# A change to a kernel

A Trainium2 kernel in Tile. Each change is traced through the code before it is run; then its result is given, and at the end why.

## The inputs

From the reference program:

~~~python
kernel_name = 'mk_prb_d2_jaxref_r8_e03c52'
~~~

The reference program's inputs, by name, type and shape:

~~~text
L0_attn_x: float32 [8, 512, 128]
L0_attn_W_q: float32 [128, 128]
L0_attn_W_dkv: float32 [128, 32]
L0_attn_W_uk: float32 [32, 128]
L0_attn_W_uv: float32 [32, 128]
L0_attn_W_o: float32 [128, 128]
L0_attn_ln_gamma: float32 [32]
L0_attn_ln_beta: float32 [32]
L0_ffn_Wg: float32 [128, 8]
L0_ffn_bg: float32 [8]
L0_ffn_W1: float32 [8, 128, 512]
L0_ffn_b1: float32 [8, 512]
L0_ffn_W2: float32 [8, 512, 128]
L0_ffn_b2: float32 [8, 128]
L1_attn_cons_vec: float32 [16]
L1_attn_Wq: float32 [128, 128]
L1_attn_bq: float32 [128]
L1_attn_Wk: float32 [128, 128]
L1_attn_bk: float32 [128]
L1_attn_Wv: float32 [128, 128]
L1_attn_bv: float32 [128]
L1_attn_cg_W: float32 [128, 16]
L1_attn_cg_b: float32 [16]
L1_attn_am_W: float32 [16, 16]
L1_attn_am_b: float32 [16]
L1_attn_ca_Win: float32 [128, 384]
L1_attn_ca_bin: float32 [384]
L1_attn_ca_Wout: float32 [128, 128]
L1_attn_ca_bout: float32 [128]
L1_attn_mc_Win: float32 [128, 384]
L1_attn_mc_bin: float32 [384]
L1_attn_mc_Wout: float32 [128, 128]
L1_attn_mc_bout: float32 [128]
L1_attn_Wo: float32 [128, 128]
L1_attn_bo: float32 [128]
L1_ffn_w1_w: float32 [512, 128]
L1_ffn_w1_s: float32 [512]
L1_ffn_w2_w: float32 [512, 128]
L1_ffn_w2_s: float32 [512]
L1_ffn_h1_w: float32 [512, 512]
L1_ffn_h1_s: float32 [512]
L1_ffn_h2_w: float32 [512, 512]
L1_ffn_h2_s: float32 [512]
L1_ffn_w3_w: float32 [128, 512]
L1_ffn_w3_s: float32 [128]
~~~

## The kernel

This version passes the check below. Parts that the changes do not touch are left out, as marked.

~~~python
import heapq
import math
from contextlib import ExitStack
import concourse.bass as bass
import concourse.tile as tile
from concourse import mybir
from concourse.bass import ts
from concourse.masks import make_identity
from concourse._compat import with_exitstack
F32 = mybir.dt.float32
FR = mybir.dt.float32r
BF16 = mybir.dt.bfloat16
# ... lines 13 to 16 left out
AX = mybir.AxisListType
PSUM = bass.MemoryType.PSUM
DRAM = bass.MemoryType.DRAM
P = 128
D = 128
NB = 8
T = 512
NT = NB * T
CB = T // P
E = 8
# ... lines 27 to 29 left out
NEG = -1e30
# ... lines 31 to 33 left out
BLK = 256
NBLK = 2 * NT // BLK + E
NSL = NBLK * BLK // P
NCH = NT // P
NW = 2 * HID + 2 * NH * D
R8, R32 = 24, 96
# ... lines 40 to 45 left out
L1B = {"cao": (0, 128), "mcq": (128, 128), "mck": (256, 128), "mcv": (384, 128), "mco": (512, 128), "wo": (640, 128)}
L1B_N = 768
COLS = {
    "gamma": (0, 1), "beta": (1, 1), "bq": (2, 1), "bk": (3, 1), "cgb": (4, 1), "amb": (5, 1),
    "caq": (6, 1), "cak": (7, 1), "mcq": (8, 1), "mck": (9, 1), "bv": (10, 1), "cav": (11, 1), "mcv": (12, 1),
    "cao": (13, 1), "mco": (14, 1), "bo": (15, 1), "w3s": (16, 1),
    "w1s": (17, 4), "w2s": (21, 4), "h1s": (25, 4), "h2s": (29, 4), "b2": (33, 8), "b1": (41, 32),
}
# ... lines 54 to 60 stand in the diff
MOE, MOE_END = 0.0, S0 * 8 - 110
SM = (MOE_END - MOE) / NBLK
L1 = S0 * 8 + 4
FFN, S1F = L1 + 1.0, 123.0
MEND = S0 * 7 + 10
def part(t, where, name, i=None, n=None):
    at, size = where[name]
    if i is not None:
        at, size = at + i * n, n
    return t[..., at : at + size]
def f(ap):
    return ap.bitcast(F32)
class Kernel:
    def __init__(self, ctx, tc, a):
        self.ctx, self.tc, self.nc, self.a = ctx, tc, tc.nc, a
# ... lines 76 to 86 left out
    def pool(self, stack, name, bufs, space=None, side="left"):
        if space is None:
            return stack.enter_context(self.tc.tile_pool(name=name, bufs=bufs, side=side, reuse_waits="tile"))
        return stack.enter_context(self.tc.tile_pool(name=name, bufs=bufs, space=space))
    def name(self, s):
        self.n += 1
        return f"{s}_{self.n}"
    def ps(self, tag="p"):
        return self.pp.tile([P, T], F32, tag=tag, name=self.name(tag))
    def tmp(self, tag, bufs, shape=(P, T), dt=F32):
        return self.wk.tile(list(shape), dt, tag=tag, name=self.name(tag), bufs=bufs)
# ... lines 98 to 102 left out
    def split_psum(self, hi, lo, x, bias=None):
        nc = self.nc
        if bias is None:
            nc.scalar.copy(hi, x)
            nc.vector.tensor_tensor(lo, x, f(hi), ALU.subtract)
        else:
            nc.scalar.activation(hi, x, AF.Identity, bias=bias)
            nc.vector.scalar_tensor_tensor(lo, x, bias, f(hi), ALU.add, ALU.subtract)
# ... lines 111 to 121 left out
    def statistics(self, xs, bufs=2):
# ... lines 123 to 150 left out
    def normalise(self, xn, x, mv, r):
        for j in range(CB):
            self.nc.vector.tensor_scalar(
                xn[:, j, :], x[:, j, :], mv[:, j, 0:1], r[:, j : j + 1], ALU.subtract, ALU.mult
            )
    def flipped(self, ctx):
        t = self.ps()
        for c in range(CB):
            self.nc.tensor.transpose(t[:, ts(c, P)], ctx[:, c, :], self.ident)
        return t
    def scatter(self, hl, d, key):
        at = 0 if key else P
        self.nc.sync.dma_start(out=d[at : at + 2 * P].rearrange("(a p) n -> p a n", p=P), in_=f(hl))
        at = 2 * P if key else 0
        self.nc.sync.dma_start(out=d[at : at + P], in_=f(hl[:, 0, :]))
    def gather8(self, u, dq, dk):
        qk = self.tmp("qk", QK, (P, 2, 2, T), FR)
        q, k = dq.rearrange("(r h) n -> r h n", h=16), dk.rearrange("(r h) n -> r h n", h=16)
        for i in range(4):
            h = slice(8 * u + 2 * i, 8 * u + 2 * i + 2)
            self.nc.sync.dma_start(out=f(qk[32 * i : 32 * i + R8, 0]), in_=q[:, h])
            self.nc.sync.dma_start(out=f(qk[32 * i : 32 * i + R8 + 2, 1]), in_=k[:, h])
        return qk
    def gather32(self, u, dq, dk):
        qk = self.tmp("qk", QK, (P, 2, 2, T), FR)
        q, k = dq.rearrange("(r h) n -> r h n", h=4), dk.rearrange("(r h) n -> r h n", h=4)
        self.nc.sync.dma_start(out=f(qk[:R32, 0]), in_=q[:, 2 * u : 2 * u + 2])
        self.nc.sync.dma_start(out=f(qk[: R32 + 2, 1]), in_=k[:, 2 * u : 2 * u + 2])
# ... lines 179 to 194 stand in the diff
        jobs = []
        if causal:
            full = [[(3, g, 0)] for g in range(2)] + [[(2, g, 0), (0, g, 384)] for g in range(2)]
            full += [[(1, 0, 0), (1, 1, 256)]]
        else:
            full = [[(c, g, 0)] for c in range(CB) for g in range(2)]
        for blocks in full:
            jobs += [(i, blocks) for i in range(4)]
        for n, (i, blocks) in enumerate(jobs):
            yield t0 + (t1 - t0) * n / len(jobs)
            rows = slice(32 * i, 32 * i + R8)
            s = self.ps1.tile([P, T], F32, tag="s1", name=self.name("s1"))
            for c, g, at in blocks:
                nk = (c + 1) * P if causal else T
                nc.tensor.matmul(
                    s[:, at : at + nk], lhsT=qk[rows, 0, g, ts(c, P)], rhs=qk[rows, 1, g, :nk], start=True, stop=True
                )
            for c, g, at in blocks:
                most = mx[:, c, 4 * g + i : 4 * g + i + 1]
                if causal:
                    nk = (c + 1) * P
                    nc.vector.tensor_tensor_reduce(
                        self.masked[:, :nk], s[:, at : at + nk], self.mask[:, T - nk :], 1.0, 2 * NEG,
                        ALU.add, ALU.max, most,
# ... lines 219 to 240 stand in the diff
        if causal:
            jobs = [[(0, g, 0)] for g in range(2)] + [[(1, g, 0), (3, g, 384)] for g in range(2)]
            jobs += [[(2, 0, 0), (2, 1, 256)]]
        else:
            jobs = [[(c, g, 0)] for c in range(CB) for g in range(2)]
        first, last = jobs[0][0], jobs[-1][-1]
        step = (t1 - t0) / len(jobs)
        def weigh(blocks, pt):
            assert self.owner[0] == owner
            for c, g, at in blocks:
                q0 = c * P if causal else 0
                for i in range(4):
                    nc.tensor.matmul(
                        pv[32 * i : 32 * i + 32, q0:], lhsT=v[:, c, 4 * u + i, 23 * g : 23 * g + 32],
                        rhs=pt[:, i, at : at + T - q0], start=(c, g, at) == first, stop=(c, g, at) == last,
                    )
        before = None
        for n, blocks in enumerate(jobs):
            pt = None
            for i in range(4):
                yield t0 + step * (n + i / 4)
                if pt is None:
                    pt = self.tmp("pt", 2, (P, 4, T))
                rows = slice(32 * i, 32 * i + R8 + 2)
                s = self.ps2.tile([P, T], F32, tag="s2", name=self.name("s2"))
                for c, g, at in blocks:
                    q0 = c * P if causal else 0
                    nc.tensor.matmul(
                        s[:, at : at + T - q0], lhsT=qk[rows, 1, g, ts(c, P)], rhs=qk[rows, 0, g, q0:],
                        start=True, stop=True,
                    )
                nc.scalar.activation(pt[:, i, :], s, AF.Exp, scale=scale)
                if i == 2 and before is not None:
                    weigh(*before)
            if causal:
                for c, g, at in blocks:
                    d = pt[:, :, at : at + P]
                    nc.gpsimd.affine_select(
                        out=d, in_=d, compare_op=ALU.is_ge, fill=0.0, base=0,
                        pattern=[[0, 4], [1, P]], channel_multiplier=-1,
                    )
            before = (blocks, pt)
# ... lines 283 to 318 stand in the diff
        yield t
        t = self.ps()
# ... lines 321 to 345 stand in the diff
        tv = tv.rearrange("p c (i g d) -> p c i g d", g=2, d=8)
        for g in range(2):
            self.nc.scalar.copy(v[:, c0 : c0 + n, :, 32 * g : 32 * g + 8], tv[:, :, :, g, :])
    def build(self):
        nc, a = self.nc, self.a
        const = self.pool(self.ctx, "const", 1)
        self.wk = self.pool(self.ctx, "wk", 2)
        self.ps1 = self.pool(self.ctx, "ps1", 2, PSUM)
        self.ps2 = self.pool(self.ctx, "ps2", 2, PSUM)
        self.pp = self.pool(self.ctx, "pp", 1, PSUM)
        self.ppv = self.pool(self.ctx, "ppv", 1, PSUM)
# ... lines 357 to 369 stand in the diff
        nc.scalar.dma_start(out=self.cols, in_=a["cols"])
        self.bg = const.tile([P, E], F32, name="bg")
        nc.scalar.dma_start(out=self.bg, in_=a["bg"].to_broadcast([P, E]))
        self.before = const.tile([P, E, E], F32, name="before")
        nc.gpsimd.memset(self.before, 1.0)
        nc.gpsimd.affine_select(
            out=self.before, in_=self.before, compare_op=ALU.is_gt, fill=0.0, base=0,
            pattern=[[1, E], [-1, E]], channel_multiplier=0,
        )
        self.dq = [dram.tile([R8 * 16, T], F32, name=f"dq{i}") for i in range(2)]
        self.dk = [dram.tile([(R8 + 2) * 16, T], F32, name=f"dk{i}") for i in range(2)]
        self.dq32 = [dram.tile([R32 * 4, T], F32, name=f"dq32{i}") for i in range(2)]
        self.dk32 = [dram.tile([(R32 + 2) * 4, T], F32, name=f"dk32{i}") for i in range(2)]
        self.xn = dram.tile([NT, D], F32, name="xn")
        self.wd = dram.tile([E * P, NW + NH + 1], F32, name="wd")
# ... lines 385 to 390 stand in the diff
            [self.weights()]
            + [self.l0_route(b) for b in range(NB)]
            + [self.l0_plan(), self.l0_experts()]
            + [s for b in range(NB) for s in self.l0_streams(b)]
            + [s for b in range(NB) for s in self.l1_streams(b)]
        )
    def weights(self):
        with ExitStack() as left, ExitStack() as right:
            yield -3000
            self.l1p = self.pool(left, "w1p", 1)
            self.lp = self.pool(right, "w0", 1, side="right")
            self.mp = self.pool(right, "moe", 2, side="right")
            self.wdg = self.lp.tile([P, 40], F32, name="wdg")
            self.nc.sync.dma_start(out=self.wdg, in_=self.a["wdg"])
            self.lat = self.lp.tile([P, NCH, LAT], F32, name="lat")
            self.best = self.lp.tile([P, NCH, E], F32, name="best")
            self.which = self.lp.tile([P, NCH, E], U32, name="which")
            yield ROUTE - 4
            self.l0_pools()
            yield ROUTE - 2
            self.constants()
            self.gates = self.l1p.tile([P, NCH, 2], F32, name="gates")
            self.slots = self.l1p.tile([P, NCH, 2], U32, name="slots")
            yield from self.l0_experts_pools()
            yield -30
            self.weight(self.wo0, self.a["wo0"])
            yield L1 - 130
            self.l1_pools()
            yield MEND
            right.close()
            yield from self.l1_ffn_pools(right)
# ... lines 422 to 427 stand in the diff
        nc.gpsimd.memset(self.v8[:, :, :, 40:41], 1.0)
        minus = self.tmp("t", 2)
        nc.vector.memset(minus[:32], -1.0)
        for i in range(2):
            nc.sync.dma_start(out=self.dk[i][R8 * 16 :], in_=minus[:32])
            nc.sync.dma_start(out=self.dk32[i][R32 * 4 :], in_=minus[:8])
    def l0_pools(self):
        nc, a = self.nc, self.a
        self.w0 = self.lp.tile([P, 2, L0W_N], FR, name="w0")
        self.weight(self.w0, a["l0w"])
        self.k0 = self.lp.tile([P, L0K_N], FR, name="k0")
# ... lines 439 to 442 left out
        nc.vector.tensor_tensor(self.k0[64:96], t[64:96, :L0K_N], f(self.k0[64:96]), ALU.subtract)
        self.rope = self.lp.tile([P, 2, T], F32, name="rope")
        nc.scalar.dma_start(out=self.rope, in_=a["rope"].rearrange("s p t -> p s t"))
    def l0_experts_pools(self):
        nc, a = self.nc, self.a
        for e in range(E):
            yield WEIGHTS + 5 * e
            we = self.mp.tile([P, NW + NH + 1], F32, tag="we", name=self.name("we"), bufs=3)
# ... lines 451 to 456 left out
            nc.gpsimd.tensor_copy(we[:, NW + NH :], self.col("b2", e))
            yield WEIGHTS + 5 * e + 8
            for n in range(2):
                nc.scalar.copy(wv[:, n, 0].bitcast(FR), wv[:, n, 1])
                nc.gpsimd.tensor_tensor(wv[:, n, 1].bitcast(FR), wv[:, n, 1], wv[:, n, 0], ALU.subtract)
            nc.gpsimd.dma_start(out=self.wd[e * P : (e + 1) * P], in_=we)
    def l0_streams(self, b):
        return [self.l0_prepare(b)] + [self.l0_unit(b, u) for u in range(2)] + [
            self.l0_softmax(b, u) for u in range(2)] + [self.l0_sum(b)]
    def l0_route(self, b):
        nc = self.nc
# ... lines 468 to 474 stand in the diff
        if b % 2 == 0:
            self.done["stats", b] = mv, r, _ = *self.statistics([x, self.done["xin", b + 1]], NB // 2), 0
            self.done["stats", b + 1] = mv, r, CB
        yield t0
        mv, r, i = self.done.pop(("stats", b))
        xn = self.mp.tile([P, CB, D], F32, tag="hi", name=self.name("xrow"), bufs=3)
        self.normalise(xn, x, mv[:, i : i + CB], r[:, i : i + CB])
        nc.sync.dma_start(out=self.xn[b * T : (b + 1) * T].rearrange("(c p) d -> p c d", p=P), in_=xn)
        t = self.ps2.tile([P, T], F32, tag="s2", name=self.name("s2"))
        for j in range(CB):
            nc.tensor.transpose(t[:, ts(j, P)], xn[:, j, :], self.ident)
        xt = self.mp.tile([P, T], F32, tag="xs", name=self.name("xt"), bufs=3)
        nc.scalar.copy(xt, t)
        if b == 0:
            self.done["x0", b] = xt
        yield t0 + SR
        t = self.ps("fy"[b % 2])
        tv = t[:, : CB * 40].rearrange("p (c n) -> p c n", n=40)
        for j in range(CB):
            nc.tensor.matmul(tv[:, j, :], lhsT=xt[:, ts(j, P)], rhs=self.wdg, start=True, stop=True)
        yield t0 + 2 * SR
        nc.vector.tensor_copy(self.lat[:, cs], tv[:, :, :LAT])
        lg = self.mp.tile([P, CB, E], F32, tag="lg", name=self.name("lg"))
        nc.vector.tensor_tensor(lg, tv[:, :, LAT:], self.bg.unsqueeze(1).to_broadcast([P, CB, E]), ALU.add)
# ... lines 499 to 502 left out
    def l0_plan(self):
        nc = self.nc
        vec, pool = nc.vector, nc.gpsimd
        def new(name, shape, dt=F32):
            return self.lp.tile([P] + list(shape), dt, name=name)
        def rising(name, n, step, base=0, per_row=0):
            t = new(name, (n,))
            pool.iota(
                t, pattern=[[step, n]], base=base, channel_multiplier=per_row, allow_small_or_imprecise_dtypes=True
            )
            return t
        yield ROUTE + 30
        rows, cols = rising("rows", P, 1), rising("cols80", NSL, P)
        blocks, fill = rising("blocks", NBLK, 1), rising("fill", NT // BLK, BLK)
        token = rising("token", NCH, P, -NT // 2, 1)
        own = rising("own", 1, 0, -P, 1)
        ones = new("ones", (P,), BF16)
        pool.memset(ones, 1.0)
        earlier = new("earlier", (P,), BF16)
        pool.affine_select(
            out=earlier, in_=ones, compare_op=ALU.is_gt, fill=0.0, base=0, pattern=[[1, P]], channel_multiplier=-1
        )
        sel = new("sel", (NCH + 1, E), BF16)
        pool.memset(sel[:, NCH:], 0.0)
# ... lines 527 to 534 stand in the diff
                blocks[:, :E].unsqueeze(1).to_broadcast([P, NCH, E]), ALU.is_equal,
            )
        vec.tensor_tensor(sel[:, :NCH], mark[:, 0], mark[:, 1], ALU.add)
        t = self.ps("f")
        pos = t[:, : (NCH + 1) * E].rearrange("p (c e) -> p c e", e=E)
        nc.tensor.matmul(
            t[:, : (NCH + 1) * E], lhsT=earlier, rhs=sel.rearrange("p c e -> p (c e)"), start=True, stop=False
        )
        for c in range(NCH):
            nc.tensor.matmul(
                pos[:, c + 1 :, :], lhsT=ones, rhs=sel[:, c : c + 1, :].to_broadcast([P, NCH - c, E]),
                start=False, stop=c == NCH - 1,
            )
        slot = new("slot", (NCH + 1, E))
        vec.tensor_copy(slot, pos)
        used = new("used", (E, NT // BLK))
        vec.tensor_tensor(
            used, slot[:, NCH, :].unsqueeze(2).to_broadcast([P, E, NT // BLK]),
            fill.unsqueeze(1).to_broadcast([P, E, NT // BLK]), ALU.is_gt,
        )
        size = new("size", (E,))
        vec.tensor_reduce(size, used, AX.X, ALU.add)
        below = new("below", (E, E))
        vec.tensor_tensor(below, self.before, size.unsqueeze(1).to_broadcast([P, E, E]), ALU.mult)
        first = new("first", (E,))
        vec.tensor_reduce(first, below, AX.X, ALU.add)
        slot = slot[:, :NCH]
# ... lines 562 to 565 left out
        slots = new("slots", (NCH, 2))
# ... lines 567 to 569 left out
        slots = slots.rearrange("p c k -> p (c k)")
# ... lines 571 to 615 left out
        total = new("total", (NCH,))
# ... lines 617 to 619 left out
    def l0_experts(self):
# ... lines 621 to 625 left out
            we = self.mp.tile([P, NW + NH + 1], FR, tag="we", name=self.name("we"), bufs=3)
            self.gathered(f(we), self.wd, self.experts[:, j : j + 1])
            xg = self.mp.tile([P, 2, D], F32, tag="xg", name=self.name("xg"))
# ... lines 629 to 645 left out
        step = SM / 2
        for n in range(2 * NBLK + LAG):
# ... lines 648 to 675 left out
            yield t0 + step * 0.5
            j, q = divmod(n - LAG, 2)
            we = fetched[j][0]
            if q == 0:
                y = self.ps("y")
            hi, lo = hs.pop(n - LAG)
            for i in range(2):
                at = 2 * HID + (2 * q + i) * D
                self.product(
                    y[:, :BLK], (we[:, at : at + D], we[:, at + HID : at + HID + D]),
                    (hi[:, ts(i, BLK)], lo[:, ts(i, BLK)]), start=q == 0 and i == 0, stop=q == 1 and i == 1,
# ... lines 687 to 689 left out
            yb = self.mp.tile([P, BLK], F32, tag="yb", name=self.name("yb"))
            nc.scalar.activation(yb, y[:, :BLK], AF.Identity, bias=f(we[:, NW + NH : NW + NH + 1]))
            yield t0 + step * 0.9
            t = self.ps()
            for i in range(2):
                nc.tensor.transpose(t[:, ts(i, P)], yb[:, ts(i, P)], self.ident)
            yt = self.mp.tile([P, 2, D], F32, tag="yt", name=self.name("yt"))
            nc.vector.tensor_copy(yt.rearrange("p a d -> p (a d)"), t[:, :BLK])
            nc.sync.dma_start(
                out=self.ys[j * BLK : (j + 1) * BLK].rearrange("(a p) d -> p a d", p=P), in_=yt
            )
            fetched.pop(j)
            turned.pop(j)
    def gathered(self, out, rows, index):
# ... lines 704 to 710 stand in the diff
            xt = self.tmp("xh", 2, dt=FR), self.tmp("xl", 2, dt=FR)
            self.split(*xt, x)
        else:
            yield t0 - 14
            x = self.tmp("xr", 2, (P, CB, D))
            nc.sync.dma_start(out=x, in_=self.xn[b * T : (b + 1) * T].rearrange("(c p) d -> p c d", p=P))
            yield t0 - 2
            xt = self.turned_rows(x)
            yield t0
# ... lines 720 to 729 stand in the diff
        yield tu
        qk = self.done.pop(("qk0", b, u))
        pv = yield from self.softmax8(qk, self.v8, (0, b), u, True, 1.0 / math.sqrt(8), tu, tu + U0)
# ... lines 733 to 739 stand in the diff
        t = self.flipped(ctx)
        hl = self.pair()
        self.split_psum(hl[:, 0, :], hl[:, 1, :], t)
        yield tu + U0 + 12
        t = self.ps()
        self.product(t, (self.wo0[:, 0], self.wo0[:, 1]), (hl[:, 0, :], hl[:, 1, :]))
        att = self.tmp("att", 1)
        nc.scalar.copy(att, t)
        self.done["att", b] = att
    def l0_sum(self, b):
        nc = self.nc
        t0 = S0 * b + S0
        yield t0 + 14
        x = self.tmp("xr", 2, (P, CB, D))
        nc.sync.dma_start(out=x, in_=self.a["x"].rearrange("(c p) d -> p c d", p=P)[:, ts(b, CB), :])
        yield t0 + 17
        att = self.done.pop(("att", b))
        t = self.ps()
        for j in range(CB):
            nc.tensor.transpose(t[:, ts(j, P)], att[:, ts(j, P)], self.ident)
        nc.vector.tensor_tensor(x, t.rearrange("p (c d) -> p c d", d=D), x, ALU.add)
        nc.sync.dma_start(out=self.x1[b].rearrange("(c p) d -> p c d", p=P), in_=x)
    def l0_latents(self, b, xt, t0):
        nc = self.nc
        lat = self.lat[:, ts(b, CB)]
        mv, r = self.statistics([lat])
        lc = self.tmp("lc", 1, (P, CB, LAT))
        nc.vector.tensor_tensor(lc, lat, mv[:, :, 0:1].to_broadcast([P, CB, LAT]), ALU.subtract)
        ln = self.tmp("ln", 1, (P, CB, 3, LAT))
        nc.vector.tensor_tensor(
            ln, lc.unsqueeze(2).to_broadcast([P, CB, 3, LAT]),
            r.unsqueeze(2).unsqueeze(3).to_broadcast([P, CB, 3, LAT]), ALU.mult,
        )
        yield t0 + 4
        p = self.ps()
# ... lines 775 to 778 left out
        p = self.ps()
# ... lines 780 to 783 left out
        t = self.ps()
        for j in range(CB):
            nc.tensor.transpose(t[:96, ts(j, P)], ln[:, j].rearrange("p a l -> p (a l)"), self.ident)
        full = self.tmp("t", 2)
        nc.scalar.activation(
# ... lines 789 to 795 stand in the diff
        p = self.ps()
        nc.tensor.matmul(p, lhsT=part(self.k0, L0K, "wuk")[:96], rhs=lst[:96], start=True, stop=True)
        c = self.turned(p, 0)
        yield t0 + 13
        p = self.ps()
        nc.tensor.matmul(p, lhsT=part(self.k0, L0K, "wuks")[:96], rhs=lst[:96], start=True, stop=True)
        self.rotated(c, p, self.dk[b % 2], True)
        yield S0 * b + 5
        t = self.ps()
        for j in range(CB):
            nc.tensor.matmul(
                t[:, ts(j, P)], lhsT=lst[:96, ts(j, P)], rhs=part(self.k0, L0K, "wuv")[:96], start=True, stop=True
            )
        self.values8(self.v8, t, 0, CB, 0, D)
        self.owner[0] = 0, b
    def turned(self, p, j):
        c = self.tmp(("tc", "ts")[j], 1)
        self.nc.vector.tensor_tensor(c, p, self.rope[:, j, :], ALU.mult)
        return c
    def rotated(self, c, p, d, key):
        r = self.turned(p, 1)
        self.nc.gpsimd.tensor_tensor(c, c, r, ALU.add)
        hl = self.pair()
        self.split(hl[:, 0, :], hl[:, 1, :], c)
        self.scatter(hl, d, key)
    def l1_pools(self):
        nc, a = self.nc, self.a
        wp = self.l1p
        self.la = wp.tile([P, 2, L1A_N], FR, name="l1a")
# ... lines 825 to 832 stand in the diff
        nc.vector.scalar_tensor_tensor(
            self.bias[:, 0:1], part(self.cols, COLS, "cao"), CAUSAL_W, t[:, 0:1], ALU.mult, ALU.add
        )
        nc.vector.tensor_scalar(self.bias[:, 1:2], part(self.cols, COLS, "mco"), META_W, None, ALU.mult)
        am = wp.tile([16, P + 1], F32, name="am")
        nc.sync.dma_start(out=am, in_=a["am"])
        p = self.ps()
        nc.tensor.matmul(p[:, 0:1], lhsT=am[:, :P], rhs=am[:, P : P + 1], start=True, stop=True)
        nc.vector.tensor_tensor(t[:, 1:2], p[:, 0:1], part(self.cols, COLS, "amb"), ALU.add)
        nc.vector.tensor_tensor(t[:, 1:2], t[:, 1:2], part(self.cols, COLS, "cgb"), ALU.add)
        nc.vector.tensor_scalar(self.bias[:, 2:3], t[:, 1:2], 0.5, None, ALU.mult)
    def l1_ffn_pools(self, st):
        nc, a = self.nc, self.a
        fp = self.pool(st, "ffn", 2, side="right")
        self.fp = fp
        def stage():
            return fp.tile([P, 2 * T], F32, tag="fh", name=self.name("stage"), bufs=5)
        self.f12 = fp.tile([P, 2, 2 * HID], FR, name="f12", bufs=1)
        self.weight(self.f12, a["f12"], stage())
        self.fh = []
        for n in ("h1", "h2"):
            w = fp.tile([P, 2, NH, HID], FR, name=n, tag=n, bufs=1)
# ... lines 855 to 859 left out
                )
            self.fh.append(w)
        self.f3 = fp.tile([P, 2, NH * D], FR, name="f3", bufs=1)
        self.weight(self.f3, a["w3"].rearrange("(c p) d -> p c d", p=P), stage())
# ... lines 864 to 871 stand in the diff
    def l1w(self, name, hl):
        return part(self.la, L1A, name)[:, hl] if name in L1A else part(self.lb, L1B, name)[:, hl]
    def col(self, name, i=0):
        return part(self.cols, COLS, name, i, 1)
    def projected(self, name, x):
        p = self.ps()
        self.product(p, (self.l1w(name, 0), self.l1w(name, 1)), x)
        return p
    def biased_rows(self, name, x, d, key):
        p = self.projected(name, x)
        hl = self.pair()
        self.split_psum(hl[:, 0, :], hl[:, 1, :], p, self.col(name))
        self.scatter(hl, d, key)
# ... lines 885 to 888 left out
    def l1_prepare(self, b):
        nc = self.nc
        t0 = L1 + S1 * b
# ... lines 892 to 894 left out
        yg = self.tmp("hl", 3, (P, 2 * CB, D))
# ... lines 896 to 904 left out
        xn = yield from self.normalised(x, t0 - 82)
        xt = self.turned_rows(xn)
        self.done["x1", b] = xt
# ... lines 908 to 910 left out
        nc.scalar.activation(mod, p, AF.Tanh, bias=self.bias[:, 2:3], scale=0.5)
        nc.vector.tensor_scalar(mod, mod, 1.0, None, ALU.add)
        yield t0 - 64
        p = self.projected("wq", xt)
        nc.vector.scalar_tensor_tensor(mod, p, self.col("bq"), mod, ALU.add, ALU.mult)
        hl = self.pair()
        self.split(hl[:, 0, :], hl[:, 1, :], mod)
        self.scatter(hl, self.dq[b % 2], False)
        yield t0 - 62
        p = self.projected("wk", xt)
        hl = self.pair()
        self.split_psum(hl[:, 0, :], hl[:, 1, :], p, self.col("bk"))
        self.scatter(hl, self.dk[b % 2], True)
        for c in range(0, CB, 2):
            yield t0 + 1.5 + c
            p = self.ps()
            for j in range(2):
                self.product(
                    p[:, ts(j, 2 * D)], (xt[0][:, ts(c + j, P)], xt[1][:, ts(c + j, P)]),
                    (self.l1w("v", 0), self.l1w("v", 1)),
                )
            self.values8(self.v8, p, c, 2, 0, 2 * D)
# ... lines 933 to 939 stand in the diff
        self.biased_rows("caq", xt, self.dq32[0], False)
        yield t0 + 38
# ... lines 942 to 951 stand in the diff
        yield tu
        qk = self.done.pop(("qk1", b, u))
        pv = yield from self.softmax8(qk, self.v8, (1, b), u, False, 0.5 / math.sqrt(8), tu, tu + 33)
# ... lines 955 to 961 stand in the diff
        p = self.flipped(ctx)
# ... lines 963 to 998 stand in the diff
            kept = self.fp.tile([P, T], F32, tag="kept", name=self.name("kept"), bufs=1)
            nc.vector.scalar_tensor_tensor(kept, p, CAUSAL_W, self.done.pop(("mixed", b)), ALU.mult, ALU.add)
            s = self.fp.tile([P, 2, T], FR, tag="summed", name=self.name("summed"), bufs=1)
            self.split(s[:, 0, :], s[:, 1, :], kept)
            nc.gpsimd.tensor_scalar(kept, kept, 1.0 - META_W, self.bias[:, 1:2], ALU.mult, ALU.add)
            self.done["summed", b] = s
            self.done["kept", b] = kept
            return
        kept = self.done.pop(("kept", b))
        nc.vector.scalar_tensor_tensor(kept, p, META_W, kept, ALU.mult, ALU.add)
        hl = self.pair()
        self.split(hl[:, 0, :], hl[:, 1, :], kept)
        yield tu + 22
        p = self.projected("wo", (hl[:, 0, :], hl[:, 1, :]))
        acc = self.tmp("acc", 2)
        nc.scalar.activation(acc, p, AF.Identity, bias=self.col("bo"))
        self.done["acc1", b] = acc
    def meta_prepare(self, b):
        nc = self.nc
        t1 = L1 + S1 * (b + 1)
        yield t1 + 9
        s = self.done["summed", b]
        sx = (s[:, 0, :], s[:, 1, :])
        self.biased_rows("mcq", sx, self.dq32[1], False)
        yield t1 + 11
        self.biased_rows("mck", sx, self.dk32[1], True)
        yield t1 + 13
        p = self.ps()
        for j in range(CB):
            self.product(
# ... lines 1029 to 1035 stand in the diff
        acc = self.done.pop(("acc1", b))
        nc.gpsimd.tensor_tensor(acc, acc, self.done.pop(("ffn", b)), ALU.add)
        x = self.tmp("xr", 2, (P, CB, D))
        nc.sync.dma_start(out=x, in_=self.x1[b].rearrange("(c p) d -> p c d", p=P))
        yield L1 + S1 * b + 117 + S1
        t = self.ps()
        for j in range(CB):
            nc.tensor.transpose(t[:, ts(j, P)], acc[:, ts(j, P)], self.ident)
        nc.vector.tensor_tensor(x, t.rearrange("p (c d) -> p c d", d=D), x, ALU.add)
        nc.sync.dma_start(out=self.a["out"].rearrange("(c p) d -> p c d", p=P)[:, ts(b, CB), :], in_=x)
    def l1_ffn(self, b):
        nc = self.nc
        t0 = FFN + S1F * b
        step = S1F / 12
        def halves():
            return self.fp.tile([P, 2, T], FR, tag="fh", name=self.name("fh"), bufs=5)
        yield t0
        xt = self.done.pop(("x1", b))
        h = []
        for c in range(NH):
            w = self.f12
            yield t0 + step * c / 2
            p = self.ps("f")
            self.product(p, (w[:, 0, ts(c, P)], w[:, 1, ts(c, P)]), xt)
            u = self.tmp("t", 2)
            nc.scalar.activation(u, p, AF.Tanh, scale=self.half[:, 0, c : c + 1])
            nc.vector.scalar_tensor_tensor(u, u, 1.0, p, ALU.add, ALU.mult)
# ... lines 1063 to 1066 left out
            hl = halves()
            self.split(hl[:, 0, :], hl[:, 1, :], u)
            h.append(hl)
        for n, s in enumerate(("h1s", "h2s")):
# ... lines 1071 to 1083 left out
            for c in range(NH):
                hl = halves()
# ... lines 1086 to 1095 left out
        nc.scalar.activation(acc, p, AF.Identity, scale=self.col("w3s"))
# ... lines 1097 to 1120 left out
        at, size = where[name]
# ... lines 1122 to 1191 left out
~~~

## The check

Each version is built for the chip and then run in the instruction-level simulator with its race detector on. The run must end, and the outputs must be finite and agree with the reference within bounds. A version can fail by a data race, a semaphore race, a deadlock, NaN or inf, wrong values, a read of memory that it has not written, or a refusal by the build. The simulator fills memory that was never written with NaN and refuses most reads of bytes that still belong to an earlier tile. Tile gives a tile its slot at its first write; tiles of one tag take their slots in the order in which the code first writes them, while other ready work may be reordered; a deadlock over slots is found when the kernel is built.

## Change 1, to the kernel above

~~~diff
--- before.py
+++ after.py
@@ -54,7 +54,7 @@
 COLS_N = 73
 S0, S1 = 60.0, 110.0
 U0 = S0 / 2
-QK = 4
+QK = 5
 LAG = 2
 ROUTE, SR = -100.0, 3.5
 WEIGHTS = -80.0
@@ -179,16 +179,19 @@
         return qk
     def shift_rows(self, mx, m, t1):
         nc = self.nc
-        mh = self.tmp("mh", 2, (P, CB, 2, m), FR)
-        nc.vector.tensor_copy(mh[:, :, 0, :], mx)
-        nc.vector.tensor_tensor(mh[:, :, 1, :], mx, f(mh[:, :, 0, :]), ALU.subtract)
+        mh = self.tmp("mh", 2, (P, CB, 2, m))
+        nc.vector.tensor_copy(mh[:, :, 0, :].bitcast(FR), mx)
+        nc.vector.tensor_tensor(mh[:, :, 1, :], mx, mh[:, :, 0, :], ALU.subtract)
         yield t1 + 2
+        n = CB * 2 * m
         t = self.ps()
-        for c in range(CB):
-            nc.tensor.transpose(t[: 2 * m, ts(c, P)], f(mh[:, c].rearrange("p a m -> p (a m)")), self.ident)
-        sh = self.tmp("sh", 1, (16, T), FR)
-        nc.scalar.copy(sh[: 2 * m], t[: 2 * m])
-        return sh
+        nc.tensor.transpose(t[:n, :P], mh.rearrange("p c a m -> p (c a m)"), self.ident)
+        sh = self.tmp("sh", 2, (64, P))
+        nc.scalar.copy(sh[:n], t[:n, :P])
+        d = self.ds[self.n_ds % len(self.ds)][:n]
+        self.n_ds += 1
+        nc.sync.dma_start(out=d, in_=sh[:n])
+        return d
     def shifts8(self, qk, causal, t0, t1):
         nc = self.nc
         mx = self.tmp("mx", 2, (P, CB, 8))
@@ -219,22 +222,28 @@
                     )
                 else:
                     nc.vector.tensor_reduce(most, s, AX.X, ALU.max)
-        sh = yield from self.shift_rows(mx, 8, t1)
-        for j in range(2):
+        d = yield from self.shift_rows(mx, 8, t1)
+        d = d.rearrange("(c a g i) q -> a i g c q", a=2, g=2, i=4)
+        for a in range(2):
             for g in range(2):
-                nc.sync.dma_start(out=f(qk[R8 + j :: 32, 0, g, :]), in_=f(sh[8 * j + 4 * g : 8 * j + 4 * g + 4]))
-    def shifts32(self, qk, t0, t1):
-        nc = self.nc
-        mx = self.tmp("mx", 2, (P, CB, 2))
-        for n in range(8):
-            yield t0 + (t1 - t0) * n / 8
-            c, g = n // 2, n % 2
+                nc.sync.dma_start(out=f(qk[R8 + a :: 32, 0, g, :]).rearrange("i (c q) -> i c q", c=CB), in_=d[a, :, g])
+    def shifts32(self, qks, t0, t1):
+        nc = self.nc
+        mx = self.tmp("mx", 2, (P, CB, 4))
+        for n in range(16):
+            yield t0 + (t1 - t0) * n / 16
+            c, h = n // 4, n % 4
             s = self.ps1.tile([P, T], F32, tag="s1", name=self.name("s1"))
-            nc.tensor.matmul(s, lhsT=qk[:R32, 0, g, ts(c, P)], rhs=qk[:R32, 1, g, :], start=True, stop=True)
-            nc.vector.tensor_reduce(mx[:, c, g : g + 1], s, AX.X, ALU.max)
-        sh = yield from self.shift_rows(mx, 2, t1)
-        for g in range(2):
-            nc.sync.dma_start(out=f(qk[R32 : R32 + 2, 0, g, :]), in_=f(sh[g : g + 3 : 2]))
+            qk = qks[h // 2]
+            nc.tensor.matmul(s, lhsT=qk[:R32, 0, h % 2, ts(c, P)], rhs=qk[:R32, 1, h % 2, :], start=True, stop=True)
+            nc.vector.tensor_reduce(mx[:, c, h : h + 1], s, AX.X, ALU.max)
+        d = yield from self.shift_rows(mx, 4, t1)
+        d = d.rearrange("(c a u g) q -> u g a c q", a=2, u=2, g=2)
+        for u in range(2):
+            for g in range(2):
+                nc.sync.dma_start(
+                    out=f(qks[u][R32 : R32 + 2, 0, g, :]).rearrange("a (c q) -> a c q", c=CB), in_=d[u, g]
+                )
     def softmax8(self, qk, v, owner, u, causal, scale, t0, t1):
         nc = self.nc
         pv = self.ppv.tile([P, T], F32, tag="pv", name=self.name("pv"))
@@ -283,36 +292,48 @@
         yield t1 + step / 2
         weigh(*before)
         return pv
-    def softmax32(self, qk, v, owner, u, scale, t0, t1):
+    def softmax32(self, qks, v, owner, scale, t0, t1):
         nc = self.nc
         pv = self.ppv.tile([P, T], F32, tag="pv", name=self.name("pv"))
-        step = (t1 - t0) / 8
-        def weigh(c, pt):
+        step = (t1 - t0) / 16
+        total = self.fp.tile([P, 4, T], F32, tag="total", name=self.name("total"), bufs=1)
+        def weigh(c, pt, before):
             assert self.owner[owner[0]] == owner[1:]
-            for g in range(2):
+            for h in range(4):
                 nc.tensor.matmul(
-                    pv[64 * g : 64 * g + 64, :], lhsT=v[:, c, 2 * u + g, :], rhs=pt[:, 2 * (c % 2) + g, :],
+                    pv[32 * h : 32 * h + 32, :], lhsT=v[:, c, h, :], rhs=pt[:, h, :],
                     start=c == 0, stop=c == CB - 1,
                 )
-        before = None
-        pt = None
+            if c > 0:
+                for h in range(4):
+                    nc.gpsimd.tensor_tensor(total[:, h], before[:, h] if c == 1 else total[:, h], pt[:, h], ALU.add)
+        pts = []
         for c in range(CB):
-            for g in range(2):
-                yield t0 + step * (2 * c + g)
-                if c % 2 == 0 and g == 0:
+            pt = None
+            for h in range(4):
+                yield t0 + step * (4 * c + h)
+                if pt is None:
                     pt = self.tmp("pt", 2, (P, 4, T))
                 s = self.ps2.tile([P, T], F32, tag="s2", name=self.name("s2"))
+                qk = qks[h // 2]
                 nc.tensor.matmul(
-                    s, lhsT=qk[: R32 + 2, 1, g, ts(c, P)], rhs=qk[: R32 + 2, 0, g, :], start=True, stop=True
+                    s, lhsT=qk[: R32 + 2, 1, h % 2, ts(c, P)], rhs=qk[: R32 + 2, 0, h % 2, :], start=True, stop=True
                 )
-                nc.scalar.activation(pt[:, 2 * (c % 2) + g, :], s, AF.Exp, scale=scale)
-            if before is not None:
-                weigh(*before)
-            before = (c, pt)
+                nc.scalar.activation(pt[:, h, :], s, AF.Exp, scale=scale)
+                if h == 1 and c > 0:
+                    weigh(c - 1, pts[-1], pts[-2] if c > 1 else None)
+            pts.append(pt)
         yield t1 + 1
-        weigh(*before)
-        return pv
-    def weighted(self, pv, ctx, u, wide, t):
+        weigh(CB - 1, pts[-1], pts[-2])
+        yield t1 + 5
+        sums = self.ps()
+        for h in range(4):
+            nc.tensor.matmul(sums[32 * h : 32 * h + 32, :], lhsT=self.ones, rhs=total[:, h], start=True, stop=True)
+        r = self.fp.tile([P, T], F32, tag="r32", name=self.name("r32"), bufs=1)
+        nc.vector.reciprocal(r, sums)
+        nc.vector.tensor_tensor(r, pv, r, ALU.mult)
+        return r
+    def weighted(self, pv, ctx, u, t):
         nc = self.nc
         pvs = self.tmp("pvs", 1)
         nc.scalar.copy(pvs, pv)
@@ -321,25 +342,16 @@
         for c in range(CB):
             nc.tensor.transpose(t[:, ts(c, P)], pvs[:, ts(c, P)], self.ident)
         out = ctx[:, :, 64 * u : 64 * u + 64]
-        if wide:
-            tv = t.rearrange("p (c i s) -> p (c i) s", c=CB, s=32)
-            r = self.tmp("r", 2, (P, 4 * CB, 2))
-            nc.vector.reciprocal(r, tv[:, :, 8:18:9])
-            tv = t.rearrange("p (c i s) -> p c i s", c=CB, s=32)
-            out = out.rearrange("p c (i g d) -> p c i g d", g=2, d=8)
-            rv = r.rearrange("p (c i) g -> p c i g", c=CB)
-            for g in range(2):
-                nc.vector.tensor_tensor(
-                    out[:, :, :, g, :], tv[:, :, :, 9 * g : 9 * g + 8],
-                    rv[:, :, :, g : g + 1].to_broadcast([P, CB, 4, 8]), ALU.mult,
-                )
-        else:
-            tv = t.rearrange("p (c g s) -> p c g s", c=CB, s=64)
-            r = self.tmp("r", 2, (P, CB, 2))
-            nc.vector.reciprocal(r, tv[:, :, :, 32])
+        tv = t.rearrange("p (c i s) -> p (c i) s", c=CB, s=32)
+        r = self.tmp("r", 2, (P, 4 * CB, 2))
+        nc.vector.reciprocal(r, tv[:, :, 8:18:9])
+        tv = t.rearrange("p (c i s) -> p c i s", c=CB, s=32)
+        out = out.rearrange("p c (i g d) -> p c i g d", g=2, d=8)
+        rv = r.rearrange("p (c i) g -> p c i g", c=CB)
+        for g in range(2):
             nc.vector.tensor_tensor(
-                out.rearrange("p c (g d) -> p c g d", d=32), tv[:, :, :, :32],
-                r.unsqueeze(3).to_broadcast([P, CB, 2, 32]), ALU.mult,
+                out[:, :, :, g, :], tv[:, :, :, 9 * g : 9 * g + 8],
+                rv[:, :, :, g : g + 1].to_broadcast([P, CB, 4, 8]), ALU.mult,
             )
     def values8(self, v, t, c0, n, at, width):
         tv = t.rearrange("p (c w) -> p c w", w=width)[:, :n, at : at + D]
@@ -357,13 +369,6 @@
         dram = self.pool(self.ctx, "dram", 1, DRAM)
         self.ident = const.tile([P, P], F32, name="ident")
         make_identity(nc, self.ident)
-        self.mask = const.tile([P, T], F32, name="mask")
-        nc.gpsimd.memset(self.mask, 0.0)
-        nc.gpsimd.affine_select(
-            out=self.mask[:, T - P :], in_=self.mask[:, T - P :], compare_op=ALU.is_ge, fill=NEG, base=0,
-            pattern=[[-1, P]], channel_multiplier=1,
-        )
-        self.masked = const.tile([P, T], BF16, name="masked")
         self.minus_half = const.tile([P, 2 * CB], F32, name="minus_half")
         nc.gpsimd.memset(self.minus_half, -0.5)
         self.cols = const.tile([P, COLS_N], F32, name="cols")
@@ -385,6 +390,8 @@
         self.ys = dram.tile([NBLK * BLK, D], F32, name="ys")
         self.x1 = [dram.tile([T, D], F32, name=f"x1_{b}") for b in range(NB)]
         self.wo0 = const.tile([P, 2, D], FR, name="wo0")
+        self.ds = [dram.tile([64, P], F32, name=f"ds{i}") for i in range(4)]
+        self.n_ds = 0
         self.done = {}
         self.owner = {}
         self.run(
@@ -422,6 +429,13 @@
             yield 1e9
     def constants(self):
         nc = self.nc
+        self.mask = self.lp.tile([P, T], F32, name="mask")
+        nc.gpsimd.memset(self.mask, 0.0)
+        nc.gpsimd.affine_select(
+            out=self.mask[:, T - P :], in_=self.mask[:, T - P :], compare_op=ALU.is_ge, fill=NEG, base=0,
+            pattern=[[-1, P]], channel_multiplier=1,
+        )
+        self.masked = self.lp.tile([P, T], BF16, name="masked")
         self.v8 = self.l1p.tile([P, CB, 8, 55], F32, name="v8")
         nc.gpsimd.memset(self.v8, 0.0)
         nc.gpsimd.memset(self.v8[:, :, :, 8:9], 1.0)
@@ -468,7 +482,7 @@
         t0 = ROUTE + SR * b
         cs = ts(b, CB)
         yield t0 - 2000
-        x = self.mp.tile([P, CB, D], F32, tag="xin", name=self.name("xin"), bufs=7)
+        x = self.mp.tile([P, CB, D], F32, tag="xin", name=self.name("xin"), bufs=6)
         nc.sync.dma_start(out=x, in_=self.a["x"].rearrange("(c p) d -> p c d", p=P)[:, cs, :])
         self.done["xin", b] = x
         yield ROUTE - 10 + b
@@ -527,8 +541,7 @@
         yield ROUTE + SR * (NB + 2)
         which = new("which2", (NCH, 2))
         vec.tensor_copy(which, self.which[:, :, :2])
-        two = new("two", (2, NCH, E))
-        mark = new("mark", (2, NCH, E))
+        two, mark = (self.mp.tile([P, 2, NCH, E], F32, tag="h", name=self.name("h")) for _ in range(2))
         for k in range(2):
             vec.tensor_tensor(
                 mark[:, k], which[:, :, k : k + 1].to_broadcast([P, NCH, E]),
@@ -704,7 +717,7 @@
         self.nc.gpsimd.indirect_dma_start(out, None, rows, bass.IndirectOffsetOnAxis(ap=index, axis=0))
     def l0_prepare(self, b):
         nc = self.nc
-        t0 = S0 * b - U0 - 16 - 20 if b else ROUTE + 7.5
+        t0 = S0 * b - U0 - 19 - 20 if b else ROUTE + 7.5
         if b == 0:
             yield t0
             x = self.done.pop(("x0", b))
@@ -720,10 +733,10 @@
         yield from self.l0_latents(b, xt, t0)
     def l0_unit(self, b, u):
         tu = S0 * b + U0 * u
-        yield tu - U0 - 16
+        yield tu - U0 - 19
         qk = self.gather8(u, self.dq[b % 2], self.dk[b % 2])
         self.done["qk0", b, u] = qk
-        yield from self.shifts8(qk, True, tu - U0 - 10, tu - 10)
+        yield from self.shifts8(qk, True, tu - U0 - 13, tu - 13)
     def l0_softmax(self, b, u):
         nc = self.nc
         tu = S0 * b + U0 * u
@@ -733,7 +746,7 @@
         if u == 0:
             self.done["ctx0", b] = self.tmp("ctx", 2, (P, CB, D))
         ctx = self.done["ctx0", b]
-        yield from self.weighted(pv, ctx, u, True, tu + U0 + 6)
+        yield from self.weighted(pv, ctx, u, tu + U0 + 6)
         if u == 0:
             return
         yield tu + U0 + 9
@@ -789,7 +802,7 @@
             full[:96], t[:96], AF.Identity,
             bias=part(self.cols, COLS, "beta")[:96], scale=part(self.cols, COLS, "gamma")[:96],
         )
-        lst = self.lp.tile([P, T], FR, tag="lst", name=self.name("lst"))
+        lst = self.lp.tile([P, T], FR, tag="lst", name=self.name("lst"), bufs=2)
         nc.vector.tensor_copy(lst[:96], full[:96])
         nc.vector.tensor_tensor(lst[32:64], full[32:64], f(lst[32:64]), ALU.subtract)
         yield t0 + 12
@@ -825,8 +838,7 @@
         for c0 in range(0, L1A_N, HID):
             n = min(HID, L1A_N - c0)
             self.weight(self.la[:, :, c0 : c0 + n], a["l1a"][:, c0 : c0 + n])
-        self.v32 = [wp.tile([P, CB, 4, 64], F32, name="v32c"), None]
-        nc.gpsimd.memset(self.v32[0], 1.0)
+        self.v32 = [wp.tile([P, CB, 4, 32], F32, name="v32c"), None]
         self.bias = wp.tile([P, 4], F32, name="bias")
         t = self.tmp("r", 2, (P, 2))
         nc.vector.tensor_scalar(t[:, 0:1], part(self.cols, COLS, "bv"), 1.0 - CAUSAL_W, None, ALU.mult)
@@ -864,8 +876,9 @@
         yield MEND + 2
         self.lb = fp.tile([P, 2, L1B_N], FR, name="l1b", bufs=1)
         self.weight(self.lb, a["l1b"], stage())
-        self.v32[1] = fp.tile([P, CB, 4, 64], F32, name="v32m", bufs=1)
-        nc.gpsimd.memset(self.v32[1], 1.0)
+        self.v32[1] = fp.tile([P, CB, 4, 32], F32, name="v32m", bufs=1)
+        self.ones = fp.tile([P, 32], F32, name="ones32", bufs=1)
+        nc.gpsimd.memset(self.ones, 1.0)
         self.half = fp.tile([P, 2, NH], F32, name="half", bufs=1)
         nc.vector.tensor_scalar(self.half[:, 0, :], part(self.cols, COLS, "w1s"), 0.5, None, ALU.mult)
         nc.vector.tensor_tensor(self.half[:, 1, :], self.half[:, 0, :], part(self.cols, COLS, "w2s"), ALU.mult)
@@ -933,7 +946,7 @@
             self.owner[0] = 1, b
             self.owner['c'] = (b,)
             nc.scalar.copy(
-                self.v32[0][:, c : c + 2, :, :32],
+                self.v32[0][:, c : c + 2],
                 p.rearrange("p (c w) -> p c w", c=2)[:, :, D:].rearrange("p c (h d) -> p c h d", d=32),
             )
         yield t0 + 36
@@ -942,10 +955,10 @@
         self.biased_rows("cak", xt, self.dk32[0], True)
     def l1_unit(self, b, u):
         tu = L1 + S1 * b + 33 * u
-        yield tu - 45
+        yield tu - 49
         qk = self.gather8(u, self.dq[b % 2], self.dk[b % 2])
         self.done["qk1", b, u] = qk
-        yield from self.shifts8(qk, False, tu - 40, tu - 8)
+        yield from self.shifts8(qk, False, tu - 43, tu - 11)
     def l1_softmax(self, b, u):
         nc = self.nc
         tu = L1 + S1 * b + 33 * u
@@ -955,7 +968,7 @@
         if u == 0:
             self.done["ctx1", b] = self.tmp("ctx", 2, (P, CB, D))
         ctx = self.done["ctx1", b]
-        yield from self.weighted(pv, ctx, u, True, tu + 39)
+        yield from self.weighted(pv, ctx, u, tu + 39)
         if u == 0:
             return
         yield tu + 43
@@ -963,36 +976,32 @@
         mixed = self.tmp("att", 1)
         nc.scalar.activation(mixed, p, AF.Identity, bias=self.bias[:, 0:1], scale=1.0 - CAUSAL_W)
         self.done["mixed", b] = mixed
-    def place32(self, kind, b, u):
-        t0 = L1 + S1 * b + 11 * u
+    def place32(self, kind, b):
+        t0 = L1 + S1 * b
         return t0 + 88 if kind == "c" else t0 + S1 + 66
     def streams32(self, kind, b):
-        return [self.unit32(kind, b, u) for u in range(2)] + [self.softmax_stream32(kind, b, u) for u in range(2)] + (
+        return [self.shifts_stream32(kind, b), self.softmax_stream32(kind, b)] + (
             [] if kind == "c" else [self.meta_prepare(b)])
-    def unit32(self, kind, b, u):
+    def shifts_stream32(self, kind, b):
         i = 0 if kind == "c" else 1
-        tu = self.place32(kind, b, u)
-        yield tu - 45
-        qk = self.gather32(u, self.dq32[i], self.dk32[i])
-        self.done["qk" + kind, b, u] = qk
-        ts_ = tu - 38
-        yield from self.shifts32(qk, ts_, ts_ + 9)
-    def softmax_stream32(self, kind, b, u):
-        nc = self.nc
-        tu = self.place32(kind, b, u)
+        tu = self.place32(kind, b)
+        yield tu - 47
+        qks = [self.gather32(u, self.dq32[i], self.dk32[i]) for u in range(2)]
+        self.done["qk" + kind, b] = qks
+        yield from self.shifts32(qks, tu - 40, tu - 20)
+    def softmax_stream32(self, kind, b):
+        nc = self.nc
+        tu = self.place32(kind, b)
         yield tu
-        qk = self.done.pop(("qk" + kind, b, u))
-        pv = yield from self.softmax32(qk, self.v32[0 if kind == "c" else 1], (kind, b), u, 1.0 / math.sqrt(32), tu, tu + 11)
-        if u == 0:
-            self.done["ctx" + kind, b] = self.tmp("ctx", 2, (P, CB, D))
-        ctx = self.done["ctx" + kind, b]
-        yield from self.weighted(pv, ctx, u, False, tu + 14)
-        if u == 0:
-            return
-        yield tu + 17
-        p = self.flipped(ctx)
+        qks = self.done.pop(("qk" + kind, b))
+        ctx = yield from self.softmax32(
+            qks, self.v32[0 if kind == "c" else 1], (kind, b), 1.0 / math.sqrt(32), tu, tu + 22
+        )
         hl = self.pair()
-        self.split_psum(hl[:, 0, :], hl[:, 1, :], p, self.col("cav" if kind == "c" else "mcv"))
+        bias = self.col("cav" if kind == "c" else "mcv")
+        nc.scalar.activation(hl[:, 0, :], ctx, AF.Identity, bias=bias)
+        nc.vector.scalar_tensor_tensor(hl[:, 1, :], ctx, bias, f(hl[:, 0, :]), ALU.add, ALU.subtract)
+        tu += 11
         yield tu + 19
         p = self.projected("cao" if kind == "c" else "mco", (hl[:, 0, :], hl[:, 1, :]))
         if kind == "c":
@@ -1029,7 +1038,7 @@
                 p[:, ts(j, P)], (s[:, 0, ts(j, P)], s[:, 1, ts(j, P)]), (self.l1w("mcv", 0), self.l1w("mcv", 1))
             )
         self.owner['m'] = (b,)
-        nc.scalar.copy(self.v32[1][:, :, :, :32], p.rearrange("p (c h d) -> p c h d", c=CB, d=32))
+        nc.scalar.copy(self.v32[1], p.rearrange("p (c h d) -> p c h d", c=CB, d=32))
     def l1_sum(self, b):
         nc = self.nc
         yield L1 + S1 * b + 114 + S1
~~~

### Trace

1. Inventory, in diff order.
- `QK` 4→5: tag "qk", 8192 B per partition per slot.
- `shift_rows`: `mh` becomes F32, one transpose, tag "sh" becomes (64,P) with two slots, and the result goes to a DRAM tile `ds`.
- `shifts8` and `shifts32` read `ds` back into `qk`; `shifts32` takes both tiles.
- `softmax32` does four heads at once, with new `total`, `sums`, `r32`. `weighted` loses its narrow branch.
- `mask` and `masked` move from `const` to `self.lp`, inside `constants`. `ds` and `n_ds` are added.
- "xin" 7→6; `two` and `mark` move to tag "h"; L0 units run 3 earlier; "lst" gets 2 slots.
- `v32` narrows to 32 columns, and `ones32` is new. The L1 units and the 32-wide streams are retimed.

2. `shift_rows` layout. With m=8, n=4*2*8=64, and row order is (c a m). The maximum sits at `4 * g + i`, so `"(c a g i) q -> a i g c q"` gives c=4 and a [4,4,128] source. The target `qk[R8 + a :: 32, 0, g, :]` is partitions 24+a, 56+a, 88+a, 120+a, split to the same shape. With m=4, n=32, h=2u+g matches `"(c a u g) q -> u g a c q"`. The layouts agree.

3. Does the unrounded second half lose anything? `hi` is still written through `.bitcast(FR)`, and `lo` is the residue `mx - hi`, which carries only the bits that `hi` dropped. It is then moved as F32 bits into `qk`, as `gather8` also does with `f(qk...)`. No value fault is seen here.

4. `ds` has four tiles in rotation, and both the write and the read-backs go through a tile of the `dram` pool. The Trainium skill (DMA: Bandwidth & Descriptors) says that one queue does not order a dependent DMA and that only the completion semaphore does; Tile generates that semaphore from the tile accesses. Rows `[:n]` are all written before the read.

5. Can five "qk" slots deadlock? Relative to an L1 block start: u0 lives −49..33, u1 −16..66, m 19..88 (two), c 41..110 (two), next u0 from 61. At 61 six are wanted. The next u0 must wait for u1's last score matmul, at 33+33/8*7.75, about 65. That matmul needs only "s2", "pt" and already loaded `qk`, none of which waits on the next u0, whose "s1" use begins at 67. c's last "s1" use is at 48+20*15/16=66.75. A stall, with no cycle.

6. `softmax32` and "pt", two slots. pt2's first write at c=2, h=0 wants pt0's slot, while `weigh(1, pt1, pt0)` stands one trip later and reads pt0. Its matmuls and GpSimd adds need pt0, pt1, `v`, `pv` and `total` only. The two "s2" slots let scores h=0 and h=1 be issued meanwhile, so other ready work can go ahead. For c=2 and c=3, `before` is not read, since the expression takes `total[:, h]`. Sums are pt0+pt1, +pt2, +pt3: complete.

7. PSUM. Each `pv[32 * h : 32 * h + 32, :]` is its own quadrant, and `start=c == 0` happens once there. The skill's PSUM page scopes the clearing to bank × written quadrants, so heads do not clear one another. The four `sums` writes follow the same pattern. `tensor_tensor(r, pv, r, ...)` has one PSUM input. Feature order 32h+d equals the old 64u+32g+d.

8. Slot order for `pv`: m reads it at 66+27=93 and c first writes at 88+22/16*5, about 94.9. c reads at 115 and the next `softmax8` first writes at about 116.2. `v32c` is rewritten at 111.5, after the last weighing at 111, so the owner assertion holds. `v32m` loses its memset, but the copy fills all 4*4*32 columns. `ones` is set at `MEND + 2`, before use.

9. "xin" with 6: x6 and x7 need x0 and x1 released by `normalise`, which needs only the statistics of pair 0. Pair 6's statistics can wait; no cycle is visible in the printed part. `two` and `mark` need two "h" slots and the pool default is 2; the other users of "h" are left out, so that stays unsettled. Space: `total`+`r32` add 10 KiB in L1 and `qk` adds 8 KiB, against smaller savings; the whole sum cannot be formed.

10. Lifetime of `mask`. `self.lp` lives on the `right` stack: `yield MEND`, then `right.close()`, then `l1_ffn_pools(right)` opens "ffn" on the same side. `MEND = S0*7+10 = 430`. The last causal unit is b=7, u=1, with tu=450, so `shifts8` runs from 407 to 437. Jobs number 5*4=20, so job n is at 407+1.5n: n=15 at 429.5, n=16 at 431, n=19 at 435.5. Jobs 16 to 19 still execute `tensor_tensor_reduce(self.masked[...], ..., self.mask[...], ...)`. Does anything keep the pool open? The other late L0 use, `lst` and `k0`, is at `S0 * b + 5` = 425, before the close. The old `mask` was in `const`, which lives for the whole kernel. No printed line extends the new one.

11. Consequence. Assuming the left-out runner goes by yielded time, four instructions read `mask` and write `masked` after their pool is closed, while `f12` and its staging tiles claim that side. If releases are gathered from every accessor after tracing, the new pool merely waits and the code still works. If a closed pool's tile may not be accessed, the build stops. Failing both, the bytes belong to an ffn tile at the read. The printed lines do not decide between these.

12. Weighing. The retimed streams, new layouts and summing trace clean. The one solid irregularity is the use of `mask` and `masked` after `right.close()`, with the tight space and tag "h" as smaller build risks. Most of this weight falls on the build, so a refusal is the likeliest failure, ahead of a read of another tile's bytes. A pass remains possible where late accessors simply delay the release.

Verdict before the run: the build refuses it (chance of passing: 36 in 100).

### Result

The version passed the check.

## Why change 1 passed

A near version deadlocked:

~~~text
DeadlockException: Deadlock detected!
Tile xr_554_2642 (needed by I-2643, InstDMACopy from kernel.py::729) is waiting for a slot of tag 'xr' of pool 'wk' (bufs=2); all of that tag's slots are held by xr_318_1667, xr_476_2311.
Tile xg_213_1221 (needed by I-1224, InstDMACopy from kernel.py::717) is waiting for a slot of tag 'xg' of pool 'moe' (bufs=2); all of that tag's slots are held by xg_148_989, xg_179_1096.
Tile lst_176_1084 (needed by I-1085, InstTensorCopy from kernel.py::806) is waiting for a slot of tag 'lst' of pool 'w0' (bufs=1); all of that tag's slots are held by lst_65_428.
[cut]
~~~

From that version to this one:

~~~diff
--- before.py
+++ after.py
@@ -483,5 +483,5 @@
         cs = ts(b, CB)
         yield t0 - 2000
-        x = self.mp.tile([P, CB, D], F32, tag="xin", name=self.name("xin"), bufs=7)
+        x = self.mp.tile([P, CB, D], F32, tag="xin", name=self.name("xin"), bufs=6)
         nc.sync.dma_start(out=x, in_=self.a["x"].rearrange("(c p) d -> p c d", p=P)[:, cs, :])
         self.done["xin", b] = x
@@ -803,5 +803,5 @@
             bias=part(self.cols, COLS, "beta")[:96], scale=part(self.cols, COLS, "gamma")[:96],
         )
-        lst = self.lp.tile([P, T], FR, tag="lst", name=self.name("lst"))
+        lst = self.lp.tile([P, T], FR, tag="lst", name=self.name("lst"), bufs=2)
         nc.vector.tensor_copy(lst[:96], full[:96])
         nc.vector.tensor_tensor(lst[32:64], full[32:64], f(lst[32:64]), ALU.subtract)
~~~

The riskiest place is `lst` under the retiming of `l0_prepare`. In `l0_latents(b)`, `p = self.ps()` at `yield t0 + 12` reads block b's `lst`; block b-1's `lst` has its last read at `yield S0 * b + 5` of that earlier block, into another `self.ps()` tile. Pool "pp" has one buffer, so tag "p" tiles take turns in code order.

For b=1 the old offset puts the first at 60-30-36+12 = 6, after block 0's read at 5. The new `- 19` puts it at 3, and its neighbour at `yield t0 + 13` at 4: both precede 5. With one `lst` slot this closes a cycle: lst1 waits for lst0's release, the value matmul that releases lst0 waits its turn in "p", and the earlier "p" tile waits for lst1. Every later block repeats it, 60b-57 against 60b-55.

`bufs=2` breaks it; the other line that differs takes a slot away from "xin", which cannot free a waiting tile. Block 2 then needs lst0 gone, and its "p" tile at 63 follows 5 easily. The near version's message shows the wait: `lst_176_1084`, an InstTensorCopy, on a slot held by `lst_65_428`. The "p" link is likely, since the printed message does not name it; the `xr` and `xg` waits are likely downstream. The slot order is Tile's stated rule.

On a chip. No chip run of this version is shown, and a pass in the simulator leaves that open.

The trace in hindsight. No step asked why `lst` needs its second slot; step 10 looked only at its last use, at 425. Step 1 recorded `"lst" gets 2 slots` and L0 moved 3 earlier, but never joined them; 6 against 5 before and 3 against 5 after would have shown why the slot is needed.

Steps 10 to 12 went wrong in weight. The times are right: four causal jobs read `mask` after `right.close()` at 430, and the passing version still has this. Each of those jobs has two blocks, though, so step 11's "four instructions" is a miscount: there are eight. But step 10 said no printed line extends `mask`, overlooking that the next pool's tiles wait for the users of earlier tiles on their own bytes, with `reuse_waits="tile"` in `pool` as by default. Step 11 listed that outcome, yet step 12 put most weight on a refusal, resting on unknown builder behaviour. The pass shows that the late accesses are tolerated here.

The counts in steps 5, 6 and 8 hold on recount, except that step 5's 33, 88 and 110 are only upper bounds: the last c score, for one, is at 88+22/16*15, about 108.6.

To carry over. When a change moves a stage earlier, recompute its first writes to every shared single-buffer tag against the previous iteration's last read of each one-slot tile; if a tile of that tag that needs the new data now comes before the tile of the same tag into which the read that frees the old writes, the two wait for each other, and a second slot for the one-slot tile breaks the cycle.
